# A change to a kernel

A Trainium2 kernel in raw Bass. Each change is traced through the code before it is run; then its result is given, and at the end why.

## The inputs

From the reference program:

~~~python
kernel_name = 'mk_recurrent_d2_jaxref_r8_e3ce61'
~~~

The reference program's inputs, by name, type and shape:

~~~text
L0_attn_x: float32 [16, 256, 128]
L0_attn_phazor: float32 [128, 2]
L0_attn_phazor_init: float32 [128, 2]
L0_attn_last_conv_re: float32 [128]
L0_attn_last_conv_im: float32 [128]
L0_ffn_router_w: float32 [128, 32]
L0_ffn_w_gate: float32 [32, 128, 96]
L0_ffn_w_up: float32 [32, 128, 96]
L0_ffn_w_down: float32 [32, 96, 128]
L0_ffn_sh_gate: float32 [128, 256]
L0_ffn_sh_up: float32 [128, 256]
L0_ffn_sh_down: float32 [256, 128]
L0_ffn_sh_gate_w: float32 [128, 1]
L1_attn_wq: float32 [128, 128]
L1_attn_bq: float32 [128]
L1_attn_wk: float32 [128, 128]
L1_attn_bk: float32 [128]
L1_attn_wv: float32 [128, 128]
L1_attn_bv: float32 [128]
L1_ffn_w_gate: float32 [8, 128]
L1_ffn_w_fc: float32 [8, 64, 128]
L1_ffn_w_proj: float32 [8, 128, 64]
~~~

## The kernel

This version passes the check below. Parts that the changes do not touch are left out, as marked.

~~~python
from contextlib import ExitStack
import concourse.bass as bass
from concourse import mybir
ALU = mybir.AluOpType
ACT = mybir.ActivationFunctionType
AX = mybir.AxisListType
F32 = mybir.dt.float32
BF16 = mybir.dt.bfloat16
I32 = mybir.dt.int32
U32 = mybir.dt.uint32
P = 128
SEQ = 256
NSEQ = 16
NT = NSEQ * SEQ // P
GT = 4
NG = NT // GT
GW = GT * P
E0, I0, TOP0 = 32, 96, 4
ISH = 256
E1, I1 = 8, 64
CH1 = E1 * I1 // P
NH = 2
HT = NT // NH
ST = -(-(HT * P * TOP0 + E0 * (P - 1)) // P // GT) * GT
SG = ST // GT
FSEQ = NSEQ // 2
VW = P + 1
NORM_AT = {-1: 3, 3: 4, 5: 5, 8: 6, 10: 7}
BATCHES = ((0, 2), (2, 2), (4, 1), (5, 1), (6, 1), (7, 1))
BT = 8
PRE, EARLY = 5, 2
EPS = 1e-5
FIRST = 2
SCALE = float(P) ** -0.5
class Chain:
    def __init__(self, eng, sem):
        self.eng, self.sem, self.n, self.base = eng, sem, 0, 0
    def mark(self, ins):
        self.n += 1
        ins.then_inc(self.sem, 1)
        return self.base + self.n
    def after(self, mark):
        self.eng.wait_ge(self.sem, mark)
    def link(self, ins):
        self.after(self.mark(ins))
    def link_beside(self, step, count):
        done = [0]
        def link(ins):
            m = self.mark(ins)
            if done[0] < count:
                step(done[0])
                done[0] += 1
            self.after(m)
        return link
def turned(b):
    return NORM_AT.get(b)
def summed(b):
    for ahead in (2, 1):
        if b >= 0 and turned(b + ahead) is not None:
            return 2 * turned(b + ahead) + 2 - ahead
    return None
def gated(b):
    if b == -1:
        return 0
    for k, (first, count) in enumerate(BATCHES[1:], 1):
        if turned(b - 2) == first + count - 1:
            return k
    return None
def batch_of(b):
    for k, (first, count) in enumerate(BATCHES):
        if first <= b // 2 < first + count:
            return k, b - 2 * first
def rsqrt_steps(nc, link, y, v, h):
    w = y.shape[-1]
    yi, vi, half, t = y.bitcast(I32), v.bitcast(I32), h[:, 0:w], h[:, w:2 * w]
    link(nc.vector.tensor_scalar(yi, vi, 1, None, ALU.logical_shift_right))
    nc.vector.tensor_scalar(half, v, -0.5, None, ALU.mult)
    link(nc.vector.tensor_scalar(yi, yi, -1.0, float(0x5F3759DF), ALU.mult, ALU.add))
    for _ in range(3):
        link(nc.vector.tensor_tensor(t, y, y, ALU.mult))
        link(nc.vector.tensor_tensor(t, t, half, ALU.mult))
        link(nc.vector.scalar_tensor_tensor(out=y, in0=t, scalar=1.5, in1=y, op0=ALU.add, op1=ALU.mult))
def build(nc, x, phazor, phazor_init, last_re, last_im, router_w, w_gate, w_up, w_down, sh_gate, sh_up,
          sh_down, sh_gate_w, wq, bq, wk, bk, wv, bv, w_gate1, w_fc, w_proj, out):
    slot_rows = [nc.dram_tensor(f"slot_rows{r}", [ST * P, P], F32, kind="Internal").ap() for r in range(NH)]
    expert_rows = [nc.dram_tensor(f"expert_rows{r}", [ST * P, P], F32, kind="Internal").ap() for r in range(NH)]
    slot_groups = [t.rearrange("(g p j) d -> g p (j d)", p=P, j=GT) for t in slot_rows]
    expert_groups = [t.rearrange("(g p j) d -> g p (j d)", p=P, j=GT) for t in expert_rows]
    x_rows = x.rearrange("b (t p) d -> p (b t) d", p=P)
    out_rows = out.rearrange("b (t p) d -> b p t d", p=P)
    ctx = ExitStack()
    with ctx:
        def sb(name, shape, dt=F32):
            return ctx.enter_context(nc.sbuf_tensor(name, shape, dt))
        def sem(name):
            return ctx.enter_context(nc.semaphore(name))
        x_tok = sb("x_tok", [P, NT, P])
        xn_tok = sb("xn_tok", [P, NT, P])
        xnT = sb("xnT", [P, NT * P])
        sh_tok = sb("sh_tok", [P, NT, P])
        w_gu = sb("w_gu", [P, E0, 2 * I0])
        w_dn = sb("w_dn", [I0, E0 * P])
        logits = sb("logits", [P, NT, E0 + 1])
        top_w = sb("top_w", [P, NT * TOP0])
        slot_of = sb("slot_of", [P, NT * TOP0], I32)
        tile_expert = sb("tile_expert", [1, NH * ST], I32)
        ident = sb("ident", [P, P])
        ones = sb("ones", [P, P])
        rw = sb("rw", [P, E0 + 1])
        shg = sb("shg", [P, ISH])
        shu = sb("shu", [P, ISH])
        shd = sb("shd", [P, ISH // P, P])
        sh_gate_t = sb("sh_gate_t", [P, NT])
        raw1 = sb("raw1", [P, 3, P])
        raw_fc = sb("raw_fc", [P, CH1, P])
        raw_pr = sb("raw_pr", [P, E1, I1])
        raw_g1 = sb("raw_g1", [E1, P])
        w1T = sb("w1T", [P, 2 * P + 2])
        fcT = sb("fcT", [P, CH1, P])
        prT = sb("prT", [P, CH1, P])
        g1T = sb("g1T", [P, E1])
        bqk = sb("bqk", [P, 2])
# ... lines 123 to 153 left out
        cum_em = route_tmp[:, 1, :].rearrange("p (e t) -> p e t", e=E0)
        pos = route_tmp[:, 2, :].rearrange("p (t e) -> p t e", t=HT)
        not_first = route_tmp[:, 3, :].rearrange("p (e t) -> p e t", e=E0)
        cnt_i = sb("cnt_i", [P, E0], I32)
        tiles_e = sb("tiles_e", [P, E0])
        tile_end = sb("tile_end", [P, E0])
        tile_cmp = sb("tile_cmp", [P, E0])
        tile_ex = sb("tile_ex", [P, 1])
        slot_i = sb("slot_i", [P, HT * TOP0], I32)
        slot_a = sb("slot_a", [P, HT * TOP0], I32)
        hs_t = [sb(f"hs_t{u}", [P, 2, SEQ]) for u in range(2)]
        hs_h = [sb(f"hs_h{u}", [P, 2, SEQ]) for u in range(2)]
        rec = sb("rec", [P, 2, SEQ])
        rows_4 = sb("rows_4", [P, 4, GT * P])
        rows = [rows_4[:, u, :] for u in range(4)]
        eo = [zeros[:, u * GT * P:(u + 1) * GT * P] for u in range(4)]
        exT = [raw_fc[:].rearrange("p c d -> p (c d)"), raw_pr[:].rearrange("p e i -> p (e i)")]
        sg = [sb(f"sg{u}", [P, GT, I0]) for u in range(2)]
        act = [sb(f"act{u}", [P, GT, I0]) for u in range(2)]
        actT = [sb(f"actT{u}", [I0, GT * P]) for u in range(2)]
        gath = [buf[:, u * 2 * TOP0 * P:(u + 1) * 2 * TOP0 * P].rearrange("p (n d) -> p n d", d=P)
                for buf in (onehot[:].rearrange("p n e -> p (n e)"), route_tmp[:].rearrange("p a n -> p (a n)"))
                for u in range(2)]
        hg = [rows_4[:, 2 * u:2 * u + 2, :].rearrange("p a (b n) -> p (a b) n", n=SEQ) for u in range(2)]
        s_rec = tab_tmp
        xn1 = rec[:].rearrange("p c (a d) -> p (c a) d", d=P)
        f_sb = trig[:].rearrange("p a t -> p (a t)")[:, 0:2 * SEQ].rearrange("p (a d) -> p a d", d=P)
        f_act = out_cs[:].rearrange("p c (a d) -> p (c a) d", d=P)
        f_w = [sb(f"f_w{u}", [P, 2 * TOP0]) for u in range(2)]
        st1 = sb("st1", [P, 4, 6])
        mv1 = sb("mv1", [P, 4, 2])
        v1 = sb("v1", [P, 4])
        r1 = sb("r1", [P, 4])
        t1 = sb("t1", [P, 8])
        key_of = hs_h[0][:, 0, :]
        v_sb = [w_gu[:].rearrange("p e n -> p (e n)")[:, u * 2 * VW:(u + 1) * 2 * VW].rearrange("p (a d) -> p a d", a=2)
                for u in range(2)]
        lg1 = sb("lg1", [P, NT, E1])
        g8, g8_i = top8[:, 0:BT, :], top8_i[:, 0:BT, :]
        g8_f = sb("g8_f", [P, BT, 2])
        gd = sb("gd", [P, BT])
        gth = sb("gth", [P, BT])
        gw2 = sb("gw2", [P, BT, 2])
        gates = sb("gates", [P, BT, E1])
        gates2 = sb("gates2", [P, BT, E1])
        gate_parts = sb("gate_parts", [P, BT, P // E1, E1], BF16)
        gT = [logits[:].rearrange("p t e -> p (t e)").bitcast(BF16)[:, u * BT * P:(u + 1) * BT * P]
              for u in range(2)]
        nmx = sb("nmx", [P, 2])
        den = sb("den", [P, 2])
        rden = sb("rden", [P, 2])
        pr = hs_h[1]
        pT = hs_t[1]
        mth = sb("mth", [P, SEQ])
        mg = sb("mg", [P, 2, P])
        o_sb = [sb(f"o_sb{u}", [P, 2, P]) for u in range(2)]
        bv_all, bv_rest = mth[0:3, 0:VW], mg[:].rearrange("p a d -> p (a d)")[0:3, 0:VW]
        bv_parts = o_sb[0][0:3, :, :].rearrange("p a d -> p (a d)").bitcast(BF16)[:, 0:3 * VW].rearrange("p (k d) -> p k d", k=3)
        fin = [raw_fc[:, 2 * u:2 * u + 2, :] for u in range(2)]
        ps = ctx.enter_context(nc.psum_tensor("ps", [P, 8, 512], F32))
        def bank(n, width=512):
            return ps[:, n, 0:width]
        x_in = [sem(f"x_in{g}") for g in range(NG)]
        phz_in = sem("phz_in")
        rw_in = sem("rw_in")
        w_in = sem("w_in")
        we_in = sem("we_in")
        zero_set = sem("zero_set")
        filled = [sem(f"filled{r}") for r in range(NH)]
        pool_c = sem("pool_c")
        sel_in = sem("sel_in")
        dve_link = sem("dve_link")
        act_link = sem("act_link")
        pool_link = sem("pool_link")
        wT_ps = sem("wT_ps")
        wT_sb = sem("wT_sb")
        xn_ready = sem("xn_ready")
        xT_ps = sem("xT_ps")
        xT_sb = sem("xT_sb")
        lg_ps = sem("lg_ps")
        lg_sb = sem("lg_sb")
        tw_in = sem("tw_in")
        tw_exp = sem("tw_exp")
        picked_ready = sem("picked_ready")
        rank_ps = sem("rank_ps")
        ex_ready = sem("ex_ready")
        exT_row = sem("exT_row")
        routed = sem("routed")
        slots_ready = sem("slots_ready")
        sent = [sem(f"sent{r}") for r in range(NH)]
        mag_ready = sem("mag_ready")
        tables = sem("tables")
        decay_ready = sem("decay_ready")
        exp_ready = sem("exp_ready")
        sh_ps = sem("sh_ps")
        sh_silu = sem("sh_silu")
        sh_gated = sem("sh_gated")
        sh_hid = sem("sh_hid")
        sh_dn = sem("sh_dn")
        sh_done = sem("sh_done")
        recurred = sem("recurred")
        s_ps = sem("s_ps")
        s_tok = sem("s_tok")
        rows_in = [sem(f"rows_in{u}") for u in range(4)]
        e_xT = sem("e_xT")
        e_xTs = sem("e_xTs")
        e_gu = sem("e_gu")
        e_sg = sem("e_sg")
        e_act = sem("e_act")
        e_aT = sem("e_aT")
        e_aTs = sem("e_aTs")
        e_dn = sem("e_dn")
        e_out = sem("e_out")
        e_stored = [sem(f"e_stored{u}") for u in range(4)]
        g_in = [sem(f"g_in{u}") for u in range(4)]
        c_f = sem("c_f")
        c_fact = sem("c_fact")
        c_xn = sem("c_xn")
        c_xnT = sem("c_xnT")
        c_xn_kept = sem("c_xn_kept")
        c_lg = sem("c_lg")
        c_lgs = sem("c_lgs")
        d_qk = sem("d_qk")
        d_v = sem("d_v")
        d_h = sem("d_h")
        d_qks = sem("d_qks")
        d_vs = sem("d_vs")
        d_hg = sem("d_hg")
        d_gd = sem("d_gd")
        d_gth = sem("d_gth")
        d_gate = sem("d_gate")
        d_gT = sem("d_gT")
        d_gTs = sem("d_gTs")
        d_gb = sem("d_gb")
        d_hs = sem("d_hs")
        d_s = sem("d_s")
        d_nmx = sem("d_nmx")
        biases = sem("biases")
        parts_zero = sem("parts_zero")
        d_p = sem("d_p")
        d_pT = sem("d_pT")
        d_pTs = sem("d_pTs")
        d_o = sem("d_o")
        d_os = sem("d_os")
        d_rden = sem("d_rden")
        d_moe = sem("d_moe")
        d_mth = sem("d_mth")
        d_fin = sem("d_fin")
        stored = [sem(f"stored{u}") for u in range(2)]
        N_W = 12
        N_FILL = 6
        RANKS_AFTER, IDS_AFTER = 2, 4
        N = NH * SG
        def half_starts(n):
            return n % SG == 0
        def half_ends(n):
            return n % SG == SG - 1
        def turned_s(n):
            b = PRE - 1 + n // 2
            return b if n and n % 2 == 0 and b < NSEQ else None
        def norm_step(n):
            since = n - (NH * SG + 1 - 5 * FSEQ // 2)
            return (since // 5, since % 5) if since >= 0 else (0, -1)
        block = ctx.enter_context(nc.Block())
        @block.sync
        def _(sp):
            for t, (a, b, src) in enumerate(((0, 2, phazor), (2, 4, phazor_init),
                                             (4, 5, last_re.rearrange("(d a) -> d a", a=1)),
                                             (5, 6, last_im.rearrange("(d a) -> d a", a=1)))):
                sp.dma_start(phz[:, a:b], src).then_inc(phz_in, 16)
            for g in range(NG):
                sp.dma_start(x_tok[:, g * GT:(g + 1) * GT, :],
                             x_rows[:, g * GT:(g + 1) * GT, :]).then_inc(x_in[g], 16)
            sp.dma_start(rw[:, 0:E0], router_w).then_inc(rw_in, 16)
            sp.dma_start(rw[:, E0:E0 + 1], sh_gate_w).then_inc(rw_in, 16)
            n = 0
            for dst, src in (
                (raw_g1[:], w_gate1),
                (shg[:], sh_gate),
                (shu[:], sh_up),
                (shd[:], sh_down.rearrange("(c p) h -> p c h", p=P)),
                (raw1[:, 0, :], wq),
                (raw1[:, 1, :], wk),
                (raw1[:, 2, :], wv),
                (bqk[:, 0:1], bq.rearrange("(d a) -> d a", a=1)),
                (bqk[:, 1:2], bk.rearrange("(d a) -> d a", a=1)),
                (bv_r[:], bv.rearrange("(a d) -> a d", a=1)),
                (raw_fc[:], w_fc.rearrange("(c e) i h -> (e i) c h", c=CH1)),
                (raw_pr[:], w_proj.rearrange("e h i -> h e i")),
            ):
                sp.dma_start(dst, src).then_inc(w_in, 16)
                n += 1
            assert n == N_W
            sp.wait_ge(pool_c, 7)
            for k in (1, 2):
                sp.dma_start(expert_sel[k * E1:(k + 1) * E1, :, :], expert_sel[0:E1, :, :]).then_inc(sel_in, 16)
            sp.wait_ge(zero_set, 1)
            for r in range(NH):
                flat = slot_rows[r].rearrange("(p c a n) d -> p c a (n d)", p=P, c=N_FILL, n=GT)
                for c in range(N_FILL):
                    sp.dma_start(flat[:, c, :, :], zeros[:, 0:GW].rearrange("p (a n) -> p a n", a=1)
                                 .to_broadcast([P, ST // GT // N_FILL, GW])).then_inc(filled[r], 16)
                if r == 0:
                    sp.dma_start(w_gu[:, :, 0:I0], w_gate.rearrange("e h i -> h e i")).then_inc(we_in, 16)
                    sp.dma_start(w_gu[:, :, I0:2 * I0], w_up.rearrange("e h i -> h e i")).then_inc(we_in, 16)
                    sp.dma_start(w_dn[:].rearrange("i (e h) -> i e h", e=E0),
                                 w_down.rearrange("e i h -> i e h")).then_inc(we_in, 16)
            def store(r, it, slot):
                sp.wait_ge(e_out, r * SG + it + 1)
                sp.dma_start(expert_groups[r][bass.ds(it, 1), :, :].rearrange("a p n -> (a p) n"),
                             eo[slot]).then_inc(e_stored[slot], 16)
            def load(r, it, slot):
                if not (isinstance(it, int) and it < 4 and r == 0):
                    sp.wait_ge(e_xT, r * SG + it - 4 + 1)
                sp.dma_start(rows[slot], slot_groups[r][bass.ds(it, 1), :, :]
                             .rearrange("a p n -> (a p) n")).then_inc(rows_in[slot], 16)
            LAG = 7
            for r in range(NH):
                if r:
                    for it in range(SG - LAG, SG):
                        store(r - 1, it, it % 4)
                sp.wait_ge(sent[r], 16 * HT * TOP0)
                for it in range(8):
                    load(r, it, it % 4)
                    if it >= LAG:
                        store(r, it - LAG, (it - LAG) % 4)
                with sp.Fori(2, SG // 4) as i:
                    for s in range(4):
                        load(r, i * 4 + s, s)
                        store(r, i * 4 + s - LAG, (s - LAG) % 4)
            def store_out(b, u):
                sp.wait_ge(d_fin, b + 1)
                sp.dma_start(out_rows[bass.ds(b, 1), :, :, :].rearrange("a p t d -> (a p) t d"),
                             fin[u]).then_inc(stored[u], 16)
            for it in range(SG - LAG, SG):
                store(NH - 1, it, it % 4)
            with sp.Fori(0, NSEQ // 2 - 1) as i:
                for u in range(2):
                    store_out(i * 2 + u, u)
            for u in range(2):
                store_out(NSEQ - 2 + u, u)
            for s in range(2):
                sp.wait_ge(stored[s], 16 * NSEQ // 2)
        @block.gpsimd
        def _(pool):
            chain = Chain(pool, pool_link)
            g = nc.gpsimd
            chain.link(g.memset(ident[:], 0.0))
            g.affine_select(out=ident[:], in_=ident[:], compare_op=ALU.not_equal, fill=1.0, base=0,
                            pattern=[[-1, P]], channel_multiplier=1).then_inc(pool_c, 1)
            pool.wait_ge(pool_c, 1)
            chain.link(g.memset(not_before[:], 0.0))
            g.affine_select(out=not_before[:], in_=not_before[:], compare_op=ALU.is_gt, fill=-1.0, base=0,
                            pattern=[[1, P]], channel_multiplier=-1).then_inc(pool_c, 1)
            g.iota(iota_e[:], [[1, E0]], base=0, channel_multiplier=0,
                   allow_small_or_imprecise_dtypes=True).then_inc(pool_c, 1)
            g.iota(iota_t1[:], [[1, SEQ]], base=1, channel_multiplier=0,
                   allow_small_or_imprecise_dtypes=True).then_inc(pool_c, 1)
            g.iota(iota_p[:], [[1, 1]], base=0, channel_multiplier=1,
                   allow_small_or_imprecise_dtypes=True).then_inc(pool_c, 1)
            g.tensor_copy(ident_bf[:], ident[:]).then_inc(pool_c, 1)
            chain.link(g.memset(expert_sel[:], 1.0))
            chain.link(g.affine_select(out=expert_sel[:], in_=expert_sel[:], compare_op=ALU.is_ge, fill=0.0,
                                       base=0, pattern=[[P, CH1], [1, P]], channel_multiplier=-I1))
            g.affine_select(out=expert_sel[:], in_=expert_sel[:], compare_op=ALU.is_ge, fill=0.0,
                            base=I1 - 1, pattern=[[-P, CH1], [-1, P]], channel_multiplier=I1).then_inc(pool_c, 1)
            def scaled(dst, table, by):
                return g.tensor_scalar(dst, table, by, None, ALU.mult)
            def cmul(re, im, ar, ai, br, bi, t0, t1):
                scaled(re, ar, br)
                scaled(im, ai, br)
                scaled(t0, ai, bi)
                chain.link(scaled(t1, ar, bi))
                g.tensor_tensor(re, re, t0, ALU.subtract)
                return g.tensor_tensor(im, im, t1, ALU.add)
            pool.wait_ge(phz_in, 64)
            pool.wait_ge(mag_ready, 1)
            g.memset(trig[:, 0, 0:1], 1.0)
            g.memset(trig[:, 1, 0:1], 0.0)
            g.tensor_copy(trig[:, 0, 1:2], cs[:, 1:2])
            chain.link(g.tensor_copy(trig[:, 1, 1:2], cs[:, 2:3]))
            n = 1
            while n < SEQ:
                last = cmul(trig[:, 0, n + 1:2 * n + 1], trig[:, 1, n + 1:2 * n + 1],
                            trig[:, 0, 1:n + 1], trig[:, 1, 1:n + 1], trig[:, 0, n:n + 1], trig[:, 1, n:n + 1],
                            tab_tmp[:, 0:n], tab_tmp[:, n:2 * n])
                n *= 2
                if n < SEQ:
                    chain.link(last)
            last.then_inc(tables, 1)
            g.memset(gate_parts[:], 0.0).then_inc(parts_zero, 1)
            for r in range(NH):
                pool.wait_ge(filled[r], 16 * N_FILL)
                for t in range(HT):
                    if t in (0, FIRST):
                        pool.wait_ge(slots_ready, r * 2 + 1 + t // FIRST)
                    for k in range(TOP0):
                        n = (r * HT + t) * TOP0 + k
                        g.indirect_dma_start(
                            out=slot_rows[r], out_offset=bass.IndirectOffsetOnAxis(ap=slot_of[:, n:n + 1], axis=0),
                            in_=xn_tok[:, r * HT + t, :], in_offset=None).then_inc(sent[r], 16)
            for b in range(NSEQ):
                r = b // (NSEQ // NH)
                if b % (NSEQ // NH) == 0:
                    for u in range(4):
                        pool.wait_ge(e_stored[u], 16 * (r + 1) * SG // 4)
                if b >= 4:
                    pool.wait_ge(c_f, b - 3)
                for j in range(2 * TOP0):
                    n = b * 2 * TOP0 + j
                    g.indirect_dma_start(
                        out=gath[b % 4][:, j, :], out_offset=None, in_=expert_rows[r],
                        in_offset=bass.IndirectOffsetOnAxis(ap=slot_of[:, n:n + 1], axis=0)).then_inc(g_in[b % 4], 16)
        @block.tensor
        def _(pe):
            pe.wait_ge(pool_c, 1)
            pe.wait_ge(rw_in, 32)
            def logits_of(it):
                pe.wait_ge(xT_sb, it + 1)
                if it >= 2:
                    pe.wait_ge(lg_sb, it - 1)
                for j in range(GT):
                    mm = pe.matmul(ps[:, 2 + it % 2, j * (E0 + 1):(j + 1) * (E0 + 1)],
                                   xnT[:, (it * GT + j) * P:(it * GT + j + 1) * P], rw[:], start=True, stop=True)
                mm.then_inc(lg_ps, 1)
            def ranks(r):
                pe.wait_ge(pool_c, 7)
                w = GT * E0
                for g in range(HT // GT):
                    pe.wait_ge(picked_ready, r * HT // GT + g + 1)
                    of = picked[:, g * GT * TOP0:(g + 1) * GT * TOP0, :].rearrange("p (t k) e -> p t k e", k=TOP0)
                    for to, rows_before in ((6, not_before), (7, ones_bf)):
                        for k in range(TOP0):
                            if to == 6:
                                into, chosen = ps[:, 6, g * w:(g + 1) * w], of[:, :, k, :]
                            else:
                                into = bank(7).rearrange("p (e t) -> p e t", t=HT)[:, :, g * GT:(g + 1) * GT]
                                chosen = of[:, :, k, :].rearrange("p t e -> p e t")
                            mm = pe.matmul(into, rows_before[:], chosen, start=(k == 0), stop=(k == TOP0 - 1))
                mm.then_inc(rank_ps, 1)
            def tile_ids(r):
                pe.wait_ge(ex_ready, r + 1)
                pe.transpose(ps[0:1, 7, 0:ST], tile_ex[0:ST, :], ident[0:ST, 0:ST]).then_inc(exT_row, 1)
            def turn_half(r):
                for it in range(r * NG // NH, (r + 1) * NG // NH):
                    pe.wait_ge(xn_ready, it + 1)
                    if it >= 2:
                        pe.wait_ge(xT_sb, it - 1)
                    for j in range(GT):
                        mm = pe.transpose(ps[:, it % 2, j * P:(j + 1) * P], xn_tok[:, it * GT + j, :], ident[:])
                    mm.then_inc(xT_ps, 1)
                    if it % (NG // NH):
                        logits_of(it - 1)
                logits_of((r + 1) * NG // NH - 1)
            turn_half(0)
            ranks(0)
            pe.wait_ge(w_in, 16 * N_W)
            pe.wait_ge(lg_sb, NG // NH)
            pe.matmul(ps[:, 2, 0:P], raw1[:, 0, :], raw1[:, 1, :], start=True, stop=True)
            pe.transpose(ps[:, 2, P:2 * P], raw1[:, 2, :], ident[:])
            pe.matmul(ps[:, 2, 2 * P:2 * P + 1], raw1[:, 0, :], bqk[:, 1:2], start=True, stop=True)
            pe.matmul(ps[:, 2, 2 * P + 1:2 * P + 2], raw1[:, 1, :], bqk[:, 0:1], start=True,
                      stop=True).then_inc(wT_ps, 1)
            for j in range(CH1):
                last = pe.transpose(ps[:, 3, j * P:(j + 1) * P], raw_fc[:, j, :], ident[:])
            last.then_inc(wT_ps, 1)
            for j in range(CH1):
                last = pe.transpose(ps[:, 4, j * P:(j + 1) * P],
                                    raw_pr[:].rearrange("h e i -> h (e i)")[:, j * P:(j + 1) * P], ident[:])
            last.then_inc(wT_ps, 1)
            pe.transpose(ps[:, 5, 0:E1], raw_g1[:], ident[0:E1, 0:E1])
            pe.matmul(ps[0:3, 5, P:2 * P], ones[0:1, 0:3], bv_r[:], start=True, stop=True)
            pe.matmul(ps[0:3, 5, 2 * P:2 * P + 1], bqk[:, 0:1].to_broadcast([P, 3]), bqk[:, 1:2], start=True,
                      stop=True).then_inc(wT_ps, 1)
            tile_ids(0)
            pe.wait_ge(wT_sb, 4)
            def shared_in(it, u, first=False):
                if not first:
                    pe.wait_ge(sh_hid, it - 1)
                xg = xnT[:, bass.ds(it * SEQ, SEQ)]
                for c in range(2):
                    pe.matmul(ps[:, 2 * u, c * SEQ:(c + 1) * SEQ], shg[:, c * P:(c + 1) * P], xg,
                              start=True, stop=True)
                for c in range(2):
                    mm = pe.matmul(ps[:, 2 * u + 1, c * SEQ:(c + 1) * SEQ], shu[:, c * P:(c + 1) * P], xg,
                                   start=True, stop=True)
                mm.then_inc(sh_ps, 1)
            def shared_out(it, u):
                pe.wait_ge(sh_hid, it + 1)
                if not (isinstance(it, int) and it < 2):
                    pe.wait_ge(sh_done, it - 1)
                for j in range(2):
                    for c in range(2):
                        mm = pe.matmul(ps[:, 4 + u, j * P:(j + 1) * P], hs_h[u][:, c, j * P:(j + 1) * P],
                                       shd[:, c, :], start=(c == 0), stop=(c == 1))
                mm.then_inc(sh_dn, 1)
            def turn_s(b):
                pe.wait_ge(recurred, b + 1)
                if not (isinstance(b, int) and b == 0):
                    pe.wait_ge(s_tok, b)
                for j in range(2):
                    mm = pe.transpose(ps[:, 7, j * P:(j + 1) * P], s_rec[:, j * P:(j + 1) * P], ident[:])
                mm.then_inc(s_ps, 1)
            HS = NSEQ // NH
# ... lines 558 to 578 left out
            pe.wait_ge(we_in, 48)
            pe.wait_ge(routed, NH)
            for b in range(EARLY, PRE):
                turn_s(b)
            def ids(at):
                _, v = nc.values_load_multi_w_load_instructions(
                    tile_expert[0:1, bass.ds(at, GT)], engines=[mybir.EngineType.PE], min_val=0, max_val=E0 - 1,
                    skip_runtime_bounds_check_because="VectorE clamps the ids to E0 - 1")
                return v
            def rows_T(n, slot, fills, first=False):
                pe.wait_ge(rows_in[slot], fills * 16)
                if not first:
                    pe.wait_ge(e_xTs, n)
                for j in range(GT):
                    mm = pe.transpose(ps[:, 0, j * P:(j + 1) * P], rows[slot][:, j * P:(j + 1) * P], ident[:])
                mm.then_inc(e_xT, 1)
            def act_T(n, u, first=False):
                pe.wait_ge(e_act, n + 1)
                if not first:
                    pe.wait_ge(e_aTs, n)
                for j in range(GT):
                    mm = pe.transpose(ps[0:I0, 5, j * P:(j + 1) * P], act[u][:, j, :], ident[:])
                mm.then_inc(e_aT, 1)
            def down(n, u, e, first=False):
                pe.wait_ge(e_aTs, n + 1)
                if not first:
                    pe.wait_ge(e_out, n)
                for j in range(GT):
                    mm = pe.matmul(ps[:, 6, j * P:(j + 1) * P], actT[u][:, j * P:(j + 1) * P],
                                   w_dn[:, bass.ds(e[j] * P, P)], start=True, stop=True)
                mm.then_inc(e_dn, 1)
            def gate_up(n, u, e, first=False):
                pe.wait_ge(e_xTs, n + 1)
                if not first:
                    pe.wait_ge(e_act, n - 1)
                for j in range(GT):
                    mm = pe.matmul(ps[:, 1 + 2 * u + j // 2, (j % 2) * 256:(j % 2) * 256 + 2 * I0],
                                   exT[u][:, j * P:(j + 1) * P],
                                   w_gu[:, bass.ds(e[j], 1), :].rearrange("p a n -> p (a n)"),
                                   start=True, stop=True)
                mm.then_inc(e_gu, 1)
            def turn_xn(p):
                pe.wait_ge(c_xn, p + 1)
                for j in range(4):
                    mm = pe.transpose(ps[:, 7, j * P:(j + 1) * P], xn1[:, j, :], ident[:])
                mm.then_inc(c_xnT, 1)
            def gate_logits(p):
                pe.wait_ge(c_xn_kept, p + 1)
                for j in range(4):
                    mm = pe.matmul(ps[:, 7, 2 * SEQ - (4 - j) * E1:2 * SEQ - (3 - j) * E1],
                                   xn_tok[:, p * 4 + j, :], g1T[:], start=True, stop=True)
                return mm
            def turn_between(p):
                if p:
                    pe.wait_ge(c_lgs, p)
                turn_xn(p)
            def logits_between(p):
                gate_logits(p).then_inc(c_lg, 1)
            def start_half(n):
                rows_T(n, n % 4, n // 4 + 1, n == 0)
                rows_T(n + 1, (n + 1) % 4, (n + 1) // 4 + 1)
                gate_up(n, n % 2, ids(n * GT), n == 0)
            def stage_e(n, turn=None):
                e_down = None if half_starts(n) else ids((n - 1) * GT)
                e_next = None if half_ends(n) else ids((n + 1) * GT)
                if e_next is not None:
                    gate_up(n + 1, (n + 1) % 2, e_next, n == 0)
                if e_next is not None and not half_ends(n + 1):
                    rows_T(n + 2, (n + 2) % 4, (n + 2) // 4 + 1)
                act_T(n, n % 2, n == 0)
                if turn is not None:
                    turn()
                if e_down is not None:
                    down(n - 1, (n - 1) % 2, e_down, n == 1)
                if half_ends(n):
                    down(n, n % 2, ids(n * GT))
# ... lines 655 to 668 left out
            def expert_sum(b, u, first):
                pe.wait_ge(d_hs, b + 1)
                if not first:
                    pe.wait_ge(d_fin, b)
                for j in range(2):
                    for c in range(CH1):
                        mm = pe.matmul(ps[:, 3, j * P:(j + 1) * P], hg[u][:, c, j * P:(j + 1) * P], prT[:, c, :],
                                       start=(c == 0), stop=(c == CH1 - 1))
                mm.then_inc(d_moe, 1)
            def turn_gates(k):
                pe.wait_ge(d_gate, k + 1)
                for j in range(4 * BATCHES[k][1]):
                    mm = pe.matmul(ps[:, j // 4, (j % 4) * P:(j % 4 + 1) * P],
                                   gate_parts[:, j, :, :].rearrange("p a e -> p (a e)"), ident_bf[:],
                                   start=True, stop=True)
                mm.then_inc(d_gT, 1)
            pe.wait_ge(sel_in, 32)
            pe.wait_ge(biases, 2)
            def turned_rows(b):
                return xn_tok[:, b * 2:b * 2 + 2, :]
            def project(b):
                pe.wait_ge(c_xn_kept, b // 2 + 1)
                if b:
                    pe.wait_ge(d_nmx, b)
                pe.matmul(ps[:, 6, 0:SEQ], w1T[:, 0:P], turned_rows(b), start=True, stop=True).then_inc(d_qk, 1)
            def values(b):
                if b:
                    pe.wait_ge(d_vs, b)
                for j in range(2):
                    pe.matmul(ps[:, 7, j * VW:(j + 1) * VW], ones_bf[:], bv_rows[:], start=True, stop=False)
                    mm = pe.matmul(ps[:, 7, j * VW:(j + 1) * VW], turned_rows(b)[:, j, :], w1T[:, P:P + VW],
                                   start=False, stop=True)
                mm.then_inc(d_v, 1)
            def scores(b):
                pe.wait_ge(d_qks, b + 1)
                for j in range(2):
                    mm = pe.matmul(ps[:, 6, j * SEQ:(j + 1) * SEQ], key_of[:, j * P:(j + 1) * P], turned_rows(b),
                                   start=True, stop=True)
                mm.then_inc(d_s, 1)
            def hidden_of(b):
                if b:
                    pe.wait_ge(d_hg, b)
                for c in range(CH1):
                    mm = pe.matmul(ps[:, 4 + c // 2, (c % 2) * SEQ:(c % 2 + 1) * SEQ], fcT[:, c, :], turned_rows(b),
                                   start=True, stop=True)
                mm.then_inc(d_h, 1)
            def turn_shares(b):
                pe.wait_ge(d_p, b + 1)
                if b:
                    pe.wait_ge(d_os, b)
                for k in range(2):
                    for j in range(2):
                        mm = pe.transpose(ps[:, 2, k * SEQ + j * P:k * SEQ + (j + 1) * P],
                                          pr[:, j, k * P:(k + 1) * P], ident[:])
                mm.then_inc(d_pT, 1)
            def spread_gates(b, batch, place):
                pe.wait_ge(d_gTs, batch + 1)
                for c in range(CH1):
                    mm = pe.matmul(ps[:, c // 2, (c % 2) * SEQ:(c % 2 + 1) * SEQ], expert_sel[:, c, :],
                                   gT[batch % 2][:, place * SEQ:(place + 1) * SEQ], start=True, stop=True)
                mm.then_inc(d_gb, 1)
            def output(b, u):
                pe.wait_ge(d_pTs, b + 1)
                for j in range(2):
                    for k in range(2):
                        mm = pe.matmul(ps[:, 2, j * P:(j + 1) * P], pT[:, k, j * P:(j + 1) * P],
                                       v_sb[u][:, k, 0:P], start=(k == 0), stop=(k == 1))
                mm.then_inc(d_o, 1)
# ... lines 737 to 765 left out
        def _(sc):
# ... lines 767 to 776 left out
            def copy_logits(it):
                sc.wait_ge(lg_ps, it + 1)
                a.copy(logits[:, it * GT:(it + 1) * GT, :].rearrange("p t e -> p (t e)"),
                       bank(2 + it % 2, GT * (E0 + 1))).then_inc(lg_sb, 1)
            def exp_top(r):
                sc.wait_ge(tw_in, r + 1)
                a.activation(tw[:], tw[:], ACT.Exp).then_inc(tw_exp, 1)
            def copy_half(r):
                for it in range(r * NG // NH, (r + 1) * NG // NH):
                    sc.wait_ge(xT_ps, it + 1)
                    a.copy(xnT[:, it * GW:(it + 1) * GW], bank(it % 2)).then_inc(xT_sb, 1)
                    if it % (NG // NH):
                        copy_logits(it - 1)
                copy_logits((r + 1) * NG // NH - 1)
                sc.wait_ge(lg_sb, (r + 1) * NG // NH)
                a.activation(sh_gate_t[:, r * HT:(r + 1) * HT], logits[:, r * HT:(r + 1) * HT, E0],
                             ACT.Sigmoid).then_inc(sh_gated, 1)
            copy_half(0)
            exp_top(0)
            sc.wait_ge(wT_ps, 4)
            a.copy(w1T[:], bank(2, 2 * P + 2)).then_inc(wT_sb, 1)
            a.copy(fcT[:].rearrange("p a b -> p (a b)"), bank(3)).then_inc(wT_sb, 1)
            a.copy(prT[:].rearrange("p a b -> p (a b)"), bank(4)).then_inc(wT_sb, 1)
            a.copy(g1T[:], bank(5, E1))
            a.copy(bv_all, ps[0:3, 5, P:P + VW]).then_inc(wT_sb, 1)
            def stage_s(it, u):
                sc.wait_ge(sh_ps, it + 1)
                if it >= 2:
                    sc.wait_ge(sh_hid, it - 1)
                a.activation(hs_t[u][:].rearrange("p a t -> p (a t)"), bank(2 * u), ACT.Silu).then_inc(sh_silu, 1)
            def copy_s(b):
                sc.wait_ge(s_ps, b + 1)
                a.copy(xnT[:, bass.ds(b * SEQ, SEQ)], ps[:, 7, 0:SEQ]).then_inc(s_tok, 1)
            for it in range(NSEQ):
                if it == NSEQ // NH:
                    copy_half(1)
                    for b in range(EARLY):
                        copy_s(b)
                stage_s(it, it % 2)
                if it == NSEQ // NH + RANKS_AFTER:
                    exp_top(1)
            for b in range(EARLY, PRE):
                copy_s(b)
            def copy_xT(n, u):
                sc.wait_ge(e_xT, n + 1)
                if not (isinstance(n, int) and n < 2):
                    sc.wait_ge(e_gu, n - 1)
                a.copy(exT[u], bank(0)).then_inc(e_xTs, 1)
            def silu_gate(n, u):
                sc.wait_ge(e_gu, n + 1)
                if not (isinstance(n, int) and n < 2):
                    sc.wait_ge(e_act, n - 1)
                a.activation(sg[u][:].rearrange("p (a b) i -> p a b i", a=2),
                             ps[:, 1 + 2 * u:3 + 2 * u, :].rearrange("p a (b i) -> p a b i", b=2)[:, :, :, 0:I0],
                             ACT.Silu).then_inc(e_sg, 1)
            def copy_out(n, slot, rnd):
                sc.wait_ge(e_dn, n + 1)
                if not (isinstance(rnd, int) and rnd == 0):
                    sc.wait_ge(e_stored[slot], rnd * 16)
                a.copy(eo[slot], bank(6)).then_inc(e_out, 1)
            for r in range(NH):
                sc.wait_ge(filled[r], 16 * N_FILL)
            def copy_aT(n, u):
                sc.wait_ge(e_aT, n + 1)
                if not (isinstance(n, int) and n < 2):
                    sc.wait_ge(e_dn, n - 1)
                a.copy(actT[u][:], ps[0:I0, 5, :]).then_inc(e_aTs, 1)
            def silu_f(p):
                sc.wait_ge(c_f, 2 * p + 2)
                a.activation(f_act, f_sb, ACT.Silu).then_inc(c_fact, 1)
            def copy_xn(p):
                sc.wait_ge(c_xnT, p + 1)
                a.copy(xn_tok[:, bass.ds(p * 4, 4), :].rearrange("p a d -> p (a d)"), bank(7)).then_inc(c_xn_kept, 1)
            def copy_gate_logits(p):
                a.copy(lg1[:, bass.ds(p * 4, 4), :].rearrange("p a e -> p (a e)"),
                       ps[:, 7, 2 * SEQ - 4 * E1:2 * SEQ]).then_inc(c_lgs, 1)
            def logits_between(p, count):
                sc.wait_ge(c_lg, count)
                copy_gate_logits(p)
            def start_half(n):
                copy_xT(n, n % 2)
                copy_xT(n + 1, (n + 1) % 2)
                silu_gate(n, n % 2)
            def stage_e(n, turn=None, after=None):
                if not half_ends(n):
                    silu_gate(n + 1, (n + 1) % 2)
                if not half_ends(n) and not half_ends(n + 1):
                    copy_xT(n + 2, n % 2)
                copy_aT(n, n % 2)
                if turn is not None:
                    turn()
                if not half_starts(n):
                    copy_out(n - 1, (n - 1) % 4, (n - 1) // 4)
                if half_ends(n):
                    copy_out(n, n % 4, n // 4)
                if after is not None:
                    after()
            def tanh_gates(k):
                sc.wait_ge(d_gd, k + 1)
                a.activation(gth[:], gd[:], ACT.Tanh, scale=0.5).then_inc(d_gth, 1)
            for n in range(N):
                q, step = norm_step(n)
                turn = after = None
                if turned_s(n) is not None:
                    turn = lambda: copy_s(turned_s(n))
                if q == 0 and step == 0:
                    sc.wait_ge(sent[0], 16 * HT * TOP0)
                if q and step == 1:
                    turn = lambda: copy_xn(q - 1)
                if q and step == 2:
                    turn = lambda: logits_between(q - 1, q)
                if step == 2:
                    after = lambda: silu_f(q)
                if step == 0 and q == FSEQ // 2 - 1:
                    after = lambda: tanh_gates(0)
                if half_starts(n):
                    start_half(n)
                stage_e(n, turn, after)
            sc.wait_ge(sent[1], 16 * HT * TOP0)
            def tanh_f(p):
                sc.wait_ge(c_f, 2 * p + 2)
                a.activation(f_act, f_sb, ACT.Tanh, scale=0.5).then_inc(c_fact, 1)
            def tanh_moe(b, first):
                sc.wait_ge(d_moe, b + 1)
                if not first:
                    sc.wait_ge(d_fin, b)
                a.activation(mth[:], bank(3, SEQ), ACT.Tanh, scale=0.5).then_inc(d_mth, 1)
            def weigh_output(b, u):
                sc.wait_ge(d_rden, b + 1)
                sc.wait_ge(d_o, b + 1)
                if b >= 2:
                    sc.wait_ge(d_fin, b - 1)
                for j in range(2):
                    last = a.activation(o_sb[u][:, j, :], ps[:, 2, j * P:(j + 1) * P], ACT.Copy,
                                        scale=rden[:, j:j + 1])
                last.then_inc(d_os, 1)
            sc.wait_ge(biases, 2)
            def shift_projected(b):
                sc.wait_ge(d_qk, b + 1)
                if b:
                    sc.wait_ge(d_s, b)
                a.activation(key_of, ps[:, 6, 0:SEQ], ACT.Identity, bias=w1T[:, 2 * P + 1:2 * P + 2],
                             scale=-SCALE).then_inc(d_qks, 1)
            def keep_values(b, u):
                sc.wait_ge(d_v, b + 1)
                if b >= 2:
                    sc.wait_ge(d_o, b - 1)
                a.copy(v_sb[u], ps[:, 7, 0:2 * VW].rearrange("p (a d) -> p a d", a=2)).then_inc(d_vs, 1)
            shift_projected(0)
            keep_values(0, 0)
            for b in range(NSEQ):
                u = b % 2
                sc.wait_ge(d_nmx, b + 1)
                for j in range(2):
                    last = a.activation(pr[:, j, :], pr[:, j, :], ACT.Exp,
                                        bias=nmx[:, j:j + 1], scale=-1.0, accum_out=den[:, j:j + 1])
                last.then_inc(d_p, 1)
                batch, place = batch_of(b)
                if place == 0:
                    sc.wait_ge(d_gT, batch + 1)
                    n = BATCHES[batch][1]
                    a.copy(gT[batch % 2][:, 0:n * 2 * SEQ],
                           ps[:, 0:n, :].rearrange("p a n -> p (a n)")).then_inc(d_gTs, 1)
                if b + 1 < NSEQ:
                    shift_projected(b + 1)
                sc.wait_ge(d_h, b + 1)
                if b >= 2:
                    sc.wait_ge(d_moe, b - 1)
                a.activation(hg[u], ps[:, 4:6, :].rearrange("p a (b n) -> p (a b) n", b=2),
                             ACT.Gelu).then_inc(d_hg, 1)
                if turned(b - 2) is not None:
                    sc.wait_ge(d_v, b + 2)
                    copy_gate_logits(turned(b - 2))
                if b + 1 < NSEQ:
                    keep_values(b + 1, 1 - u)
                sc.wait_ge(d_pT, b + 1)
                a.copy(pT[:].rearrange("p a b -> p (a b)"), bank(2)).then_inc(d_pTs, 1)
                if b:
                    tanh_moe(b - 1, b == 1)
                if b and gated(b - 1) is not None:
                    tanh_gates(gated(b - 1))
                if turned(b + 1) is not None:
                    tanh_f(turned(b + 1))
                if turned(b - 1) is not None:
                    copy_xn(turned(b - 1))
                weigh_output(b, u)
            tanh_moe(NSEQ - 1, False)
        @block.vector
        def _(dve):
            v = nc.vector
            chain = Chain(dve, dve_link)
            link = chain.link
            v.memset(zeros[:, 0:GW], 0.0).then_inc(zero_set, 1)
            v.memset(ones_bf[:], 1.0)
            v.memset(ones[:], 1.0)
            link(v.memset(not_first, 1.0))
            link(v.memset(not_first[:, :, 0:1], 0.0))
            def row_stats(t):
                if t % GT == 0:
                    dve.wait_ge(x_in[t // GT], 16)
                return v.bn_stats(stats[:, t, :], x_tok[:, t, :])
            def norm0(r, beside=None):
                beside = beside or (lambda k: None)
                T0, T1 = r * HT, (r + 1) * HT
                for t in range(T0, T1):
                    last = row_stats(t)
                    if t % 4 == 3:
                        beside((t - T0) // 4)
# ... lines 985 to 995 left out
                for t in range(T0, T1):
                    last = v.tensor_scalar(xn_tok[:, t, :], x_tok[:, t, :], mean[:, t:t + 1], rstd[:, t:t + 1],
                                           ALU.subtract, ALU.mult)
                    if t % GT == GT - 1:
# ... lines 1000 to 1074 left out
            def shared_hidden(it):
                u = it % 2
                dve.wait_ge(sh_silu, it + 1)
                if it >= 2:
                    dve.wait_ge(sh_dn, it - 1)
                v.tensor_tensor(hs_h[u][:].rearrange("p a t -> p (a t)"), hs_t[u][:].rearrange("p a t -> p (a t)"),
                                bank(2 * u + 1), ALU.mult).then_inc(sh_hid, 1)
            def shared_gated(it):
                dve.wait_ge(sh_dn, it + 1)
                v.tensor_tensor(sh_tok[:, it * 2:it * 2 + 2, :],
                                ps[:, 4 + it % 2, 0:SEQ].rearrange("p (a d) -> p a d", a=2),
                                sh_gate_t[:, it * 2:it * 2 + 2].rearrange("p (n a) -> p n a", a=1)
                                .to_broadcast([P, 2, P]), ALU.mult).then_inc(sh_done, 1)
            def shared_step(it):
                shared_hidden(it)
                if it % HS:
                    shared_gated(it - 1)
            def twice(row):
                return row.rearrange("p (a t) -> p a t", a=1).to_broadcast([P, 2, SEQ])
# ... lines 1094 to 1127 left out
            HS = NSEQ // NH
# ... lines 1129 to 1154 left out
            def hidden(n, u):
                dve.wait_ge(e_sg, n + 1)
                if not (isinstance(n, int) and n < 2):
                    dve.wait_ge(e_aT, n - 1)
                v.tensor_tensor(act[u][:].rearrange("p (a b) i -> p a b i", a=2),
                                sg[u][:].rearrange("p (a b) i -> p a b i", a=2),
                                ps[:, 1 + 2 * u:3 + 2 * u, :].rearrange("p a (b i) -> p a b i", b=2)[:, :, :, I0:2 * I0],
                                ALU.mult).then_inc(e_act, 1)
            def sum_step(b, n, marks):
                w, j, k = f_w[b % 2], n % 2, n // 2
                if n == 0:
                    link(v.tensor_copy(w[:], top_w[:, b * 2 * TOP0:(b + 1) * 2 * TOP0]))
                    dve.wait_ge(g_in[b % 4], 16 * 2 * TOP0 * (b // 4 + 1))
                into = f_sb[:, 2 * (b % 2) + j, :]
                if k:
# ... lines 1170 to 1177 left out
            def sum_experts(b):
                marks = []
                for n in range(2 * TOP0):
                    sum_step(b, n, marks)
            def row(b, j):
                return x_tok[:, b * 2 + j, :]
            def mix(p, tanh):
                dve.wait_ge(c_fact, p + 1)
                if tanh:
                    link(v.scalar_tensor_tensor(out=f_sb, in0=f_act, scalar=1.0, in1=f_sb, op0=ALU.add, op1=ALU.mult))
                dve.wait_ge(s_tok, NSEQ)
                link(v.tensor_tensor(f_sb, f_sb if tanh else f_act, xnT[:, p * 2 * SEQ:(p + 1) * 2 * SEQ]
                                     .rearrange("p (a d) -> p a d", d=P), ALU.mult))
                xb = x_tok[:, p * 4:(p + 1) * 4, :]
                link(v.scalar_tensor_tensor(out=xb, in0=f_sb, scalar=0.5 if tanh else 1.0, in1=xb,
                                            op0=ALU.mult, op1=ALU.add))
            def stats1(p):
                for j in range(4):
                    last = v.bn_stats(st1[:, j, :], row(p * 2, j))
                link(last)
                for j in range(4):
                    last = v.bn_aggr(mv1[:, j, :], st1[:, j, :])
                link(last)
            def rstd1(beside=None):
                marks = []
                lk = link if beside is None else chain.link_beside(lambda n: sum_step(beside, n, marks), 2 * TOP0)
                lk(v.tensor_scalar(v1[:], mv1[:, :, 1], EPS, None, ALU.add))
                rsqrt_steps(nc, lk, r1[:], v1[:], t1[:])
            def norm1(p):
                if p:
                    dve.wait_ge(c_xnT, p)
                for j in range(4):
                    last = v.tensor_scalar(xn1[:, j, :], row(p * 2, j), mv1[:, j, 0:1], r1[:, j:j + 1],
                                           ALU.subtract, ALU.mult)
                last.then_inc(c_xn, 1)
            def each(w, nt):
                return w.rearrange("p (t a) -> p t a", a=1).to_broadcast([P, nt, E1])
# ... lines 1215 to 1282 left out
            def least(b, u):
                dve.wait_ge(d_s, b + 1)
                dve.wait_ge(d_vs, b + 1)
                for j in range(2):
                    last = v.tensor_scalar(pr[:, j, :], ps[:, 6, j * SEQ:(j + 1) * SEQ], v_sb[u][:, j, P:VW], None,
                                           ALU.add, ALU.min, accum_out=nmx[:, j:j + 1])
                last.then_inc(d_nmx, 1)
            def gate_hidden(b, u):
                dve.wait_ge(d_gb, b + 1)
                dve.wait_ge(d_hg, b + 1)
                v.tensor_tensor(hg[u], hg[u], ps[:, 0:2, :].rearrange("p a (b n) -> p (a b) n", b=2),
                                ALU.mult).then_inc(d_hs, 1)
# ... lines 1295 to 1321 left out
_INS = ['L0_attn_x', 'L0_attn_phazor', 'L0_attn_phazor_init', 'L0_attn_last_conv_re', 'L0_attn_last_conv_im',
# ... lines 1323 to 1325 left out
_OUTS = [((NSEQ, SEQ, P), 'float32')]
def kernel(**inputs):
# ... lines 1328 to 1333 left out
    for name in _INS:
        a = _np.ascontiguousarray(inputs[name])
        arrays[f"in_{name}_dram"] = a
        args.append(nc.dram_tensor(f"in_{name}_dram", a.shape, _mybir.dt.from_np(a.dtype), kind="ExternalInput").ap())
    for i, (shape, dtype) in enumerate(_OUTS):
        dt = _mybir.dt.from_np(_np.dtype(dtype))
        args.append(nc.dram_tensor(f"out_{i}_dram", shape, dt, kind="ExternalOutput").ap())
# ... lines 1341 to 1345 left out
~~~

## The check

Each version is built for the chip and then run in the instruction-level simulator with its race detector on. The run must end, and the outputs must be finite and agree with the reference within bounds. A version can fail by a data race, a semaphore race, a deadlock, NaN or inf, wrong values, a read of memory that it has not written, or a refusal by the build. The simulator fills memory that was never written with NaN and refuses most reads of bytes that still belong to an earlier tile. The race detector takes semaphore waits and drains, with what follows from them, as order. Queue order serves between TensorE's matmuls and transposes, except in the row-tile case below; on another engine it does not order a compute instruction's write after an earlier compute instruction's read, whatever the distance. It also counts as data races, when nothing orders them, two engines on one PSUM bank and 32-partition quadrant, reads included; two matmuls from different row tiles of one tiling mode into one bank and quadrant; and two Pool instructions in which different Q7 cores both read or both write the same 16 partitions, the cores being counted from each operand's start partition. A wait on an engine's compute instruction covers its earlier compute instructions. Most reads of SBUF or PSUM bytes last written under another tensor's name are refused, padding included.

## Change 1, to the kernel above

~~~diff
--- before.py
+++ after.py
@@ -30,6 +30,7 @@
 BT = 8
 PRE, EARLY = 5, 2
 EPS = 1e-5
+IN_FLIGHT = 3
 FIRST = 2
 SCALE = float(P) ** -0.5
 class Chain:
@@ -449,6 +450,8 @@
                         pool.wait_ge(slots_ready, r * 2 + 1 + t // FIRST)
                     for k in range(TOP0):
                         n = (r * HT + t) * TOP0 + k
+                        if n - r * HT * TOP0 >= IN_FLIGHT:
+                            pool.wait_ge(sent[r], 16 * (n - r * HT * TOP0 - IN_FLIGHT + 1))
                         g.indirect_dma_start(
                             out=slot_rows[r], out_offset=bass.IndirectOffsetOnAxis(ap=slot_of[:, n:n + 1], axis=0),
                             in_=xn_tok[:, r * HT + t, :], in_offset=None).then_inc(sent[r], 16)
@@ -459,6 +462,8 @@
                         pool.wait_ge(e_stored[u], 16 * (r + 1) * SG // 4)
                 if b >= 4:
                     pool.wait_ge(c_f, b - 3)
+                if b:
+                    pool.wait_ge(g_in[(b - 1) % 4], 16 * 2 * TOP0 * ((b - 1) // 4 + 1))
                 for j in range(2 * TOP0):
                     n = b * 2 * TOP0 + j
                     g.indirect_dma_start(
~~~

### Trace

1. The diff, hunk by hunk.
 - Hunk 1 adds the Python constant `IN_FLIGHT = 3`. It allocates nothing.
 - Hunk 2 adds, before each row scatter on the Pool queue, `pool.wait_ge(sent[r], 16 * (n - r * HT * TOP0 - IN_FLIGHT + 1))`. It touches semaphores `sent[0]` and `sent[1]`, with `slot_of`, `xn_tok` and `slot_rows[r]` unchanged.
 - Hunk 3 adds, before each batch of gathers, `pool.wait_ge(g_in[(b - 1) % 4], 16 * 2 * TOP0 * ((b - 1) // 4 + 1))`. It touches `g_in[0..3]`.

2. Constants. NT = 16 * 256 / 128 = 32, HT = 16, TOP0 = 4, so each half issues 64 scatters. Every scatter adds 16 to `sent[r]`, for a final 1024. The other printed waits on it, `sp.wait_ge(sent[r], 16 * HT * TOP0)` and two on the Scalar queue, ask for 1024, which is the total. They need every increment, so no subset can meet them.

3. Can the new `sent` waits hang? Let m = n - r * 64. At m = 0, 1, 2 there is no wait. At m = 3 the threshold is 16 with three scatters issued, supplying up to 48. At m = 30 it is 16 * 28 = 448 with 480 available. At m = 63 it is 16 * 61 = 976 with 1008 available. For r = 1, n = 64 gives m = 0 and a separate semaphore, so the count starts afresh. Each threshold is reachable from DMAs already issued earlier in the queue; no hang comes from here.

4. Which increments meet the m = 3 wait? The queue holds scatters 0, 1 and 2, each issued with `.then_inc(sent[r], 16)`, and no wait stands between them except `slots_ready` at t = 0. All three are in flight on one semaphore when the Pool waits for 16. The meant meaning is that scatter 0 has landed.
 The Trainium skill's page "DMA: Bandwidth & Descriptors" says a DMA's 16 is made of separate increments from SDMA engines that finish independently, and that with two DMAs in flight on one semaphore a wait for the first's count can pass through the second's early increments. The value 16 can therefore consist of, say, 10 increments from scatter 0, 4 from scatter 1 and 2 from scatter 2.

5. Does Pool issue order fix which DMA supplies the 16? The same page states that nothing orders DMAs across the 16 engines, and that only a full count shows that data has landed. Sharing the Pool queue does not settle it. Nor does another semaphore intervene: `slots_ready` is waited on only at t = 0 and t = FIRST = 2, and says nothing of scatter completion. Different increments can meet this wait.

6. Middle and last trips. At m = 30, scatters up to 29 are issued. Threshold 448 means 28 of 30, so the remaining two DMAs' increments may stand in for missing ones. At m = 63, threshold 976 is 61 of 63 and is equally ambiguous. With a window of 1, every issued increment would have been required; with 3, every wait from m = 3 on is partial. The finding occurs on 61 waits per half, the first already at r = 0, t = 0, k = 3.

7. Does the early wakeup corrupt data? Each scatter reads an `xn_tok` row and writes rows at `slot_of` indices. The version before the diff issued all 64 with no throttle, and consumers still wait for the full 1024 before loading `slot_rows`. The values do not depend on the throttle, so neither wrong values nor unwritten reads follow from it.

8. Hunk 3. At b = 1 the wait is `g_in[0]` >= 128; the 8 gathers of b = 0 have supplied exactly 128 at most. At b = 5 it is `g_in[0]` >= 256, with the gathers of b = 0 and b = 4 issued, total 256. At b = 15 it is `g_in[2]` >= 16 * 8 * 4 = 512, with b = 2, 6, 10, 14 giving 512. Every one needs all increments issued so far, because `g_in[(b - 1) % 4]` is next raised at b + 3, later in this queue. So these are unambiguous.

9. Could hunk 3 lock against `pool.wait_ge(c_f, b - 3)`? For b = 4 the Pool needs `c_f` >= 1, which follows the batch 0 gathers, already issued. The new wait needs only the previous batch, issued with nothing behind it blocking. The VectorE summing lines are partly left out, but the wait for `g_in` itself depends only on DMA completion. No cycle appears.

10. Weighing. Hunk 3 closes. Hunk 2 places partial waits on a semaphore shared by three DMAs in flight, and that ambiguity exists on every schedule from the fourth scatter on. It comes before any consumer of the data. The residual doubt is whether the checker treats same-queue Pool DMA completions as ordered. The forecast is a semaphore race on `sent[0]`.

Verdict before the run: it fails with a semaphore race (chance of passing: 17 in 100).

### Result

The version failed with a semaphore race.

~~~text
SemaphoreRace: Pool (I-458) waits for semaphore $135 sent0 >= 16, which can be met by Pool (I-449) (incremented it to 16) and also by Pool (I-455) (incremented it to 48): on hardware the wait may pass after either.
~~~

## Trying a fix

Step 4 found this fault: Pool's wait for `sent0` >= 16 is the m = 3 wait, with I-449 and I-455 among the outstanding scatters. A repair must demand every issued increment; waiting once per `IN_FLIGHT` scatters does so in both halves without changing consumers' semaphores.

~~~diff
--- before.py
+++ after.py
@@ -451,6 +451,7 @@
                     for k in range(TOP0):
                         n = (r * HT + t) * TOP0 + k
-                        if n - r * HT * TOP0 >= IN_FLIGHT:
-                            pool.wait_ge(sent[r], 16 * (n - r * HT * TOP0 - IN_FLIGHT + 1))
+                        issued = n - r * HT * TOP0
+                        if issued and issued % IN_FLIGHT == 0:
+                            pool.wait_ge(sent[r], 16 * issued)
                         g.indirect_dma_start(
                             out=slot_rows[r], out_offset=bass.IndirectOffsetOnAxis(ap=slot_of[:, n:n + 1], axis=0),
~~~

The waits now fall at 3, 6, up to 63 issued scatters and ask for 48, 96, up to 1008, exactly what has been issued. Later increments follow each wait, so none can stand in, and at most three scatters of one half are in flight. The final 1024 is unchanged. Pool waits only on DMAs already issued, so a deadlock is unlikely; the gather waits also use full counts. A fault the first one hid remains the small risk. Chance of passing: 94 in 100.

The patched version passed the check.

The run confirms that the check finds no fault with waits at 48, 96, up to 1008; the patched version was not run on a chip. The patch cures the race but adds order: scatter 3 now also waits for scatters 1 and 2, so the sliding window is given up. "A repair must demand every issued increment" holds for one shared semaphore; with a semaphore per slot, that slot's full count would do.

## Why change 1 failed

The rule behind it is on the Trainium skill's DMA page: a DMA's 16 increments come from engines that finish independently, so two DMAs in flight on one semaphore can mix their counts.

On a chip the wait can truly pass early. The printed data would still be safe: the printed readers of `slot_rows` and the overwrite of `xn_tok` wait for `16 * HT * TOP0` = 1024, the full total, and the unthrottled kernel needed no earlier order. Not run on a chip.

The trace in hindsight. The forecast was right. Step 4 decided it, with steps 5 and 6 extending it: thresholds 16 of 48, 448 of 480 and 976 of 1008, and 61 such waits per half, all recount correctly. Step 4 is false in one detail: "no wait stands between them except `slots_ready` at t = 0"; that wait comes before scatter 0, so no wait at all stands between the three. Step 1 is too wide in two places: hunk 2 waits only from the fourth scatter of each half, as step 3 then says, and hunk 3 adds no wait before the first batch of gathers.

The message settles the doubt in step 10: Pool queue order does not make the completions ordered. The patched version keeps the `g_in` waits of steps 8 and 9, so its run supports their closure in the check, though no run tested that hunk alone. Step 9 left the partly omitted summing lines unread.

To carry over. When a change adds a throttle that waits for part of a DMA semaphore's count, list every DMA on that semaphore whose issue is not ordered after the wait. One that the threshold does not count can help meet it, unless its increments are ordered after those that the wait counts.
